# A change to a kernel

A Trainium2 kernel in raw Bass. Each change is traced through the code before it is run; then its result is given, and at the end why.

## The inputs

From the reference program:

~~~python
kernel_name = 'mk_seq_preln_d2_jaxref_r4_1a75cc'
~~~

The reference program's inputs, by name, type and shape:

~~~text
L0_attn_x: float32 [2, 1024, 1024]
L0_attn_wq: float32 [1024, 1024]
L0_attn_wk: float32 [1024, 256]
L0_attn_wv: float32 [1024, 256]
L0_attn_wo: float32 [1024, 1024]
L0_ffn_W_res: float32 [16, 1024]
L0_ffn_W_pre: float32 [4, 1024]
L0_ffn_W_post: float32 [4, 1024]
L0_ffn_H_res_base: float32 [4, 4]
L0_ffn_H_pre_base: float32 [4]
L0_ffn_H_post_base: float32 [4]
L0_ffn_gate: float32 [1]
L0_ffn_W_branch: float32 [256, 256]
L1_attn_Wq: float32 [1024, 1024]
L1_attn_Wk: float32 [1024, 256]
L1_attn_Wv: float32 [1024, 256]
L1_attn_Wo: float32 [1024, 1024]
L1_ffn_W_base: float32 [1024, 1024]
L1_ffn_b_base: float32 [1024]
L1_ffn_W_gate: float32 [8, 1024]
L1_ffn_W_thr: float32 [1024]
L1_ffn_b_thr: float32 [1]
L1_ffn_A_w: float32 [8, 16, 1024]
L1_ffn_B_w: float32 [8, 1024, 16]
~~~

## The kernel

This version passes the check below. Parts that the changes do not touch are left out, as marked.

~~~python
from contextlib import ExitStack, contextmanager
import numpy as np
import concourse.bass as bass
from concourse import mybir
F32 = mybir.dt.float32
F32R = mybir.dt.float32r
BF16 = mybir.dt.bfloat16
ALU = mybir.AluOpType
ACT = mybir.ActivationFunctionType
AX = mybir.AxisListType
P = 128
B, S, D = 2, 1024, 1024
T = B * S
NT = T // P
ST_ = S // P
KC = D // P
HD = 32
NG = 8
GH = 4
BANK = 512
NQC = S // BANK
NX_BUF = 6
NX_AHEAD = 4
LN_EPS = 1e-5
RMS_EPS = 1.1920929e-07
THETA = 10000.0
MASKED = -1e30
N_WCHUNK = 12
ds = bass.ds
# ... lines 30 to 35 stand in the diff
    return max(0, ki * P - qc * BANK)
def score_uses():
    out = []
    for qt in range(ST_):
        for kc in range(qt // 4 + 1):
            n = min(BANK, (qt + 1) * P - kc * BANK)
            m = BANK // n if BANK % n == 0 else 1
            for h in range(0, GH, m):
                out.append((qt, kc, n, tuple(range(h, h + m)), kc == qt // 4))
    return out
USES = score_uses()
SECOND_HALF = [qt for qt, *_ in USES].index(ST_ // 2)
PIECES = 8
def columns(step):
    what, e, _ = step
    n = BANK - unit_offset(e)
    return 2 * max(n, BANK // 2) if what == "ST" else 4 * n
def iteration(full_s=True, proj=True, ahead=False):
    steps = [[("ST", e + 1, 0), ("ST", e + 1, 1), ("PV", e, 0), ("PV", e, 1)] for e in range(NU)]
    steps[-1] = steps[-1][2:]
    after = {step: [] for unit in steps for step in unit}
    first = []
    if proj:
        quarter = lambda c, i: [("P", c, k) for k in range(i * PIECES // 4, (i + 1) * PIECES // 4)]
        first = quarter(0, 0)
        for i, step in enumerate(steps[0][:3]):
# ... lines 62 to 73 left out
        for step in window:
# ... lines 75 to 90 left out
    order = [("ST", 0, 0), ("ST", 0, 1)] + ([("HI", 1), ("LO", 1), ("RS", 1)] if full_s else []) + first
    for unit in steps:
        for step in unit:
            order += [step] + after[step]
    return order + [("NORM", 1)]
def prologue():
    order = []
    for p in range(6):
        for c in range(2):
            for i in range(PIECES):
                order += [("P", p, c, i)]
        if p in VALUES:
            order += [("VT", p, 0), ("VT", p, 1)]
    out, k, n = [], 0, 0
    for step in order:
# ... lines 106 to 118 left out
def bank_plan(order, spare=()):
    last, plan, n, held = {}, {}, 0, None
    for step in order:
        what = step[0]
        if what == "P" and step[-1] == 0:
            held = spare[len([k for k in plan if k[0] == "P"]) % len(spare)] if spare else \
                min((0, 1), key=lambda x: last.get(x, -1))
            plan[step[:-1]] = [None, held, last.get(held, -1)]
        if what == "P" and step[-1] == PIECES - 1:
            plan[step[:-1]][0] = n
            last[held], held = n, None
            n += 1
        if what in ("S", "MT", "VT"):
            bank = min((x for x in (0, 1) if x != held), key=lambda x: last.get(x, -1))
            plan[step] = [n, bank, last.get(bank, -1)]
            last[bank] = n
            n += 1
    return plan, n
def attention(nc, sem, layer, x_in, wqkv, cos_in, sin_in, swap, oT_d):
    kT_d = nc.dram_tensor(f"kT_{layer}", (2, B, NG * HD, S), F32, kind="Internal").ap()
    q_d = nc.dram_tensor(f"q_{layer}", (2, 2, P, S), F32, kind="Internal").ap()
    m_d = nc.dram_tensor(f"rowmax_{layer}", (2, GH * ST_, P), F32, kind="Internal").ap()
    scale = 1.0 / float(np.sqrt(np.float32(HD)))
    s = {n: sem(f"a{layer}_{n}") for n in (
        "const", "table", *(f"xf{i}" for i in range(NX_BUF)), *(f"xl{i}" for i in range(NX_AHEAD)), "stats", "pow", "z_ready", "zT_ready", "zT_hi", "zT_evac",
# ... lines 144 to 150 stand in the diff
    stacked, k_stacked = [[s[f"qs{i}{c}"] for c in range(2)] for i in range(2)], (s["ks0"], s["ks1"])
    QS, KS = 3 * 16, 3 * 16
    ZT0, W0, SH0, R0, E0, PV0, AC0, N0, ST0, DMA0 = 4, 2, 1, 4, 2, 2, 2, 1, 2, 16
    pro, body, body6, body7 = prologue(), iteration(), iteration(proj=False), iteration(False, False)
    ahead7 = iteration(False, False, True)
    plan_pro, U_PRO = bank_plan(pro, spare=(2, 3, 4, 5))
    plan = {id(order): bank_plan(order)[0] for order in (body, body6, body7, ahead7)}
    U_IT, U_IT6 = bank_plan(body)[1], bank_plan(body6)[1]
    U_BATCH = U_PRO + 6 * U_IT + U_IT6 + 1
    RB = 20
    with ExitStack() as ctx:
        def sb(name, shape, dt=F32):
            return ctx.enter_context(nc.sbuf_tensor(f"a{layer}_{name}", shape, dt))
        ident = sb("ident", [P, P])
        identb = sb("identb", [P, P], BF16)
        negmask = sb("negmask", [P, P], BF16)
        ones = sb("ones", [P, HD])
        nhalf = sb("nhalf", [P, 1])
        cos = sb("cos", [P, S])
        sin = sb("sin", [P, S])
        xin = [sb(f"xin{i}", [P, D]) for i in range(2)]
        stat = [sb(f"stat{i}", [P, 2, 6]) for i in range(2)]
        mv = [sb(f"mv{i}", [P, 4]) for i in range(2)]
        xT = [sb(f"xT_{n}", [P, KC, S], F32R) for n in ("hi", "lo")]
        wraw = [sb(f"wraw{i}", [P, KC, P]) for i in range(2)]
        w = [[sb(f"w_{n}{i}", [P, KC, P], F32R) for n in ("hi", "lo")] for i in range(2)]
        rot = [sb(f"rot{i}", [P, BANK]) for i in range(2)]
        swp = [sb(f"swp{i}", [P, BANK]) for i in range(2)]
        stg = [sb(f"stg_{n}", [P, S], F32R) for n in ("hi", "lo")]
        qst = [sb(f"qst{i}", [P, GH, S], F32R) for i in range(2)]
        kst = [sb(f"kst{i}", [P, S], F32R) for i in range(2)]
        vT = sb("vT", [P, S])
        vall = sb("vall", [P, ST_, NG * HD])
        vg = [sb(f"vg{i}", [P, ST_, HD]) for i in range(2)]
        prob = [sb(f"prob{i}", [P, GH, BANK]) for i in range(2)]
        mx = sb("mx", [P, 2, GH * ST_])
        mT = sb("mT", [GH * ST_, P])
        pvs = sb("pvs", [P, BANK])
        dens = sb("dens", [P, BANK])
        oT = [sb(f"oT{i}", [P, BANK]) for i in range(2)]
        pst = ctx.enter_context(nc.psum_tensor(f"a{layer}_pst", [P, 2, 2, BANK], F32))
        psh = ctx.enter_context(nc.psum_tensor(f"a{layer}_psh", [P, 2, BANK], F32))
        ppv = ctx.enter_context(nc.psum_tensor(f"a{layer}_ppv", [P, BANK], F32))
# ... lines 194 to 199 stand in the diff
        def bank(i):
            return psh[:, i, :] if i < 2 else pst[:, (i - 2) // 2, i % 2, :]
        def pst_banks(k, half):
# ... lines 203 to 208 stand in the diff
            batch(B - 1, True)
        def over_groups(b, eng, group, last):
            u0 = 1 + b * U_BATCH + U_PRO
            with eng.Fori(0, NG // 2 - 1) as j:
                for par in range(2):
                    group(body, b, j * 2 + par, j, par, u0 + (j * 2 + par) * U_IT)
            group(body6, b, NG - 2, NG // 2 - 1, 0, u0 + 6 * U_IT)
            group(body7 if last else ahead7, b, NG - 1, NG // 2 - 1, 1, u0 + 6 * U_IT + U_IT6)
        @block.sync
        def _(sp):
            def load_w(n, chunk, par):
                sp.wait_ge(s["w_ready"], n + 1)
                sp.dma_start(wraw[par][:, :, :], wqkv[chunk]).then_inc(w_loaded[par], 16)
            def store_k(b, p):
                sp.wait_ge(s["q_lo"], b * RB + 2 * p + 2)
                for part in range(2):
                    sp.dma_start(kT_d[part, ds(b, 1), p * P:(p + 1) * P, :].rearrange("o p n -> p (o n)"),
                                 stg[part][:, :].bitcast(F32)).then_inc(s["k_out"], 16)
            def stack_queries(u, par, c):
                cols = slice(c * BANK, (c + 1) * BANK)
                for part in range(2):
                    sp.dma_start(q_d[par, part, :, cols], stg[part][:, cols].bitcast(F32)).then_inc(s["q_out"], 16)
                sp.wait_ge(s["q_out"], (u + 1) * 32)
                for row, part in enumerate((0, 1, 0)):
                    sp.dma_start(qst[par][row * HD:(row + 1) * HD, :, cols].bitcast(F32),
                                 q_d[par, part, :, cols].rearrange("(h p) n -> p h n", p=HD))\
                        .then_inc(stacked[par][c], 16)
            def stack_keys(b, g, par):
                for row, part in enumerate((0, 0, 1)):
                    src = kT_d[part, ds(b, 1), ds(g * HD, HD), :].rearrange("o p n -> p (o n)")
                    sp.dma_start(kst[par][row * HD:(row + 1) * HD, :].bitcast(F32), src).then_inc(k_stacked[par], 16)
            def row_max(b, g, par):
                n = b * NG + g
# ... lines 242 to 246 left out
            def store_o(b, g, qc):
                sp.wait_ge(s["norm_done"], N0 + (b * NG + g) * 2 + qc + 1)
                sp.dma_start(oT_d[ds(g, 1), :, ds(b * ST_ + qc * 4, 4), :].rearrange("o p t n -> p (o t) n"),
                             oT[qc][:, :].rearrange("p (t n) -> p t n", n=P)).then_inc(o_stored[qc], 16)
            def group(order, b, g, gh, par, u):
                n = b * NG + g
                for what, k, *_ in order:
                    if what == "WL":
                        load_w(b * N_WCHUNK + g + 8, g + 8, par)
                    if what == "RS" and k == 0:
                        sp.wait_ge(s["st_ready"], ST0 + (n * NU + CHUNK_END[0]) * 2 + 2)
                        sp.wait_ge(s["q_lo"], b * RB + 4 + (g + 2) * 2 + 1)
                        stack_queries(b * 2 * NG + (g + 2) * 2, par, 0)
                    if what == "RK":
                        sp.wait_ge(s["st_ready"], ST0 + n * 2 * NU + 2 * NU)
                        sp.sem_inc(s["sp_turn"], 1)
                        stack_keys(b, g + 2, par)
                    if what == "RS" and k == 1:
                        sp.wait_ge(s["q_lo"], b * RB + 4 + (g + 1) * 2 + 2)
                        stack_queries(b * 2 * NG + (g + 1) * 2 + 1, 1 - par, 1)
                    if what == "MT":
                        row_max(b, g + 1, 1 - par)
                    if what == "NORM":
                        store_o(b, g, k)
                    if what == "XL":
# ... lines 272 to 277 stand in the diff
                        sp.dma_start(x_next[k % NX_AHEAD], x_in[ds((b + 1) * S + k * P, P), :])\
                            .then_inc(x_loaded[k % NX_AHEAD], 16)
            for credited in (s["m_out"], *o_stored):
                sp.sem_inc(credited, DMA0)
            for k in range(ST_):
                if k == NX_BUF:
                    load_w(0, 0, 0)
                    sp.dma_start(cos[:, :], cos_in).then_inc(s["table"], 16)
                    sp.dma_start(sin[:, :], sin_in).then_inc(s["table"], 16)
                    load_w(1, 1, 1)
                if k >= NX_BUF:
                    sp.wait_ge(s["zT_ready"], ZT0 + (k - NX_BUF) * 2 + 2)
                sp.dma_start(xbuf[k % NX_BUF], x_in[k * P:(k + 1) * P, :]).then_inc(x_first[k % NX_BUF], 16)
            def batch(b, last):
                sp.wait_ge(s["zT_ready"], ZT0 + (b + 1) * 2 * ST_)
                sp.sem_inc(s["sp_turn"], 1)
                for p in range(2, 8):
                    load_w(b * N_WCHUNK + p, p, p % 2)
                    if p in (2, 3):
                        store_k(b, p - 2)
                    if p in (4, 7):
                        g = p // 7
                        sp.wait_ge(s["k_out"], b * 64 + 64)
                        sp.sem_inc(s["sp_turn"], 1)
                        sp.wait_ge(s["st_ready"], ST0 + b * NG * 2 * NU)
                        sp.sem_inc(s["sp_turn"], 1)
# ... lines 304 to 306 left out
                        for c in range(2 - g):
                            sp.wait_ge(s["q_lo"], b * RB + 4 + 2 * g + c + 1)
                            stack_queries(b * 2 * NG + g * 2 + c, g, c)
                over_groups(b, sp, group, last)
            batches(sp, batch)
            for qc in range(NQC):
                sp.wait_ge(o_stored[qc], DMA0 + 16 * B * NG)
            for par in range(2):
                sp.wait_ge(w_loaded[par], 16 * (B * N_WCHUNK // 2 + 1))
        @block.gpsimd
        def _(pool):
            def reciprocal_deviation(tile, k):
                pool.wait_ge(s["stats"], tile + 1)
                pool.tensor_tensor(mv[k % 2][:, 3:4], mv[k % 2][:, 2:3], nhalf[:, :], ALU.pow).then_inc(s["pow"], 1)
            def copy_v(b, g, par):
                pool.sem_inc(s["pool_turn"], 1)
                pool.tensor_copy(vg[par][:, :, :], vall[:, :, ds(g * HD, HD)]).then_inc(s["vg_ready"], 1)
            def group(order, b, g, gh, par, u):
                n = b * NG + g
                for what, e, *half in order:
                    if what == "ST" and half == [1] and e in DIAGONAL:
                        off = unit_offset(e)
                        pool.wait_ge(s["exp_done"], E0 + (n * NU + e) * 2 + 2)
                        pool.sem_inc(s["pool_turn"], 1)
                        blk = prob[e % 2][:, :, off:off + P]
# ... lines 332 to 337 stand in the diff
                    pool.wait_ge(s["pv_done"], PV0 + n * NU + NU)
                    copy_v(b, g + 2, par)
            pool.memset(ident[:, :], 0.0)
            pool.memset(negmask[:, :], 0.0)
            pool.memset(ones[:, :], 1.0)
            pool.memset(nhalf[:, :], -0.5)
            pool.drain()
            for i in range(2):
                pool.memset(kst[i][96:97, :].bitcast(F32), -1.0)
            pool.drain()
            pool.affine_select(out=ident[:, :], in_=ident[:, :], compare_op=ALU.not_equal, fill=1.0, base=0,
                               pattern=[[-1, P]], channel_multiplier=1)
            pool.affine_select(out=negmask[:, :], in_=negmask[:, :], compare_op=ALU.is_ge, fill=MASKED, base=0,
                               pattern=[[-1, P]], channel_multiplier=1)
            pool.drain()
            pool.tensor_copy(identb[:, :], ident[:, :])
            pool.drain().then_inc(s["const"], 1)
            for k in range(ST_):
                reciprocal_deviation(k, k)
            def batch(b, last):
                pool.wait_ge(s["v_ready"], b * 4 + 4)
                copy_v(b, 0, 0)
                copy_v(b, 1, 1)
                over_groups(b, pool, group, last)
            batches(pool, batch)
        @block.scalar
        def _(act):
            def w_hi(n, half_n, par):
                act.wait_ge(w_loaded[par], half_n * 16 + 16)
                act.wait_ge(s["roped"], 2 * n + 2)
                act.activation(w[par][0][:, :, :], wraw[par][:, :, :], ACT.Copy).then_inc(s["w_hi"], 1)
            def xT_hi(tile, k, banks):
                for half in range(2):
                    act.wait_ge(s["zT_ready"], ZT0 + tile * 2 + half + 1)
                    act.activation(xT[0][:, 4 * half:4 * half + 4, k * P:(k + 1) * P],
                                   banks(k, half).rearrange("p (k n) -> p k n", n=P), ACT.Copy).then_inc(s["zT_hi"], 1)
            def part_hi(n, c):
                act.wait_ge(s["roped"], R0 + 2 * n + c + 1)
                act.activation(stg[0][:, c * BANK:(c + 1) * BANK], rot[c][:, :], ACT.Copy).then_inc(s["q_hi"], 1)
            def group(order, b, g, gh, par, u):
                n = b * NG + g
                for what, k, *part in order:
                    if what == "ST":
                        off = unit_offset(k)
# ... lines 382 to 389 stand in the diff
                        act.wait_ge(s["pv_done"], PV0 + n * NU + k + 1)
                        act.wait_ge(s["norm_done"], q + 1)
                        act.copy(pvs[:, :], ppv[:, :]).then_inc(s["acc_copied"], 1)
                        act.copy(dens[:, :], pden[:, :]).then_inc(s["acc_copied"], 1)
                    if what == "WS":
                        w_hi(b * N_WCHUNK + g + 7, b * 6 + gh + 3 + par, 1 - par)
                    if what == "XC":
                        xT_hi((b + 1) * ST_ + k, k, psh_banks)
                    if what == "HI" and k == 0:
                        act.wait_ge(stacked[1 - par][0], (b * 4 + gh + par + 1) * QS)
                        part_hi(b * N_WCHUNK + g + 6, 0)
                    if what == "HI" and k == 1:
                        act.wait_ge(stacked[par][1], (b * 4 + gh + 1) * QS)
                        part_hi(b * N_WCHUNK + g + 5, 1)
            act.drain().then_inc(s["exp_done"], E0)
            act.drain().then_inc(s["acc_copied"], AC0)
            for k in range(ST_):
                xT_hi(k, k, pst_banks)
                if k == 1:
                    w_hi(0, 0, 0)
            def batch(b, last):
                for p in range(6):
                    w_hi(b * N_WCHUNK + p + 1, b * 6 + (p + 1) // 2, (p + 1) % 2)
                    if p == 1:
# ... lines 414 to 424 left out
        def _(dve):
# ... lines 426 to 429 left out
            def statistics(buf, k):
# ... lines 431 to 435 left out
                dve.tensor_scalar(mv[k % 2][:, 2:3], mv[k % 2][:, 1:2], LN_EPS, None, ALU.add)\
# ... lines 437 to 447 left out
            def rotate(u, at, c):
# ... lines 449 to 455 left out
                dve.tensor_tensor(rot[c][:, :], rot[c][:, :], swp[c][:, :], ALU.add).then_inc(s["roped"], 1)
# ... lines 457 to 468 left out
            def max_rows(u, at):
                dve.tensor_tensor(mx_hq[0][:, :, 4:], mx_hq[0][:, :, 4:], mx_hq[1][:, :, 4:], ALU.max)\
                    .then_inc(s["mx_ready"], 1)
                dve.wait_ge(s["sh_ready"], u + 1)
                dve.tensor_copy(mT[:, :], psh[0:GH * ST_, at, 0:P]).then_inc(s["sh_free"], 1)
                dve.drain().then_inc(s["mT_ready"], 1)
            def group(order, b, g, gh, par, u):
                n = b * NG + g
                for step in order:
                    what, k = step[:2]
                    if what == "P" and step[-1] == PIECES - 1:
                        i, at, _ = plan[id(order)][step[:-1]]
                        rotate(u + i, at, 0 if k == "next" else k)
                    if what == "S":
                        i, at, _ = plan[id(order)][step]
                        maximum(u + i, at, k)
                    if what == "MT":
                        i, at, _ = plan[id(order)][step]
                        dve.drain()
                        dve.wait_ge(s["m_out"], DMA0 + (n + 1) * 16)
                        max_rows(u + i, at)
                    if what == "XS":
                        i = k % NX_AHEAD
                        dve.wait_ge(x_loaded[i], (b * (ST_ // NX_AHEAD) + k // NX_AHEAD) * 16 + 16)
                        statistics(x_next[i], k)
                    if what == "XN":
# ... lines 495 to 500 stand in the diff
                        w_lo(b * N_WCHUNK + g + 7, 1 - par)
                    if what == "NORM":
                        q = n * 2 + k
                        dve.drain()
                        dve.wait_ge(s["acc_copied"], AC0 + 2 * q + 2)
                        dve.reciprocal(dens[:, :], dens[:, :])
                        dve.drain()
                        dve.wait_ge(o_stored[k], DMA0 + n * 16)
                        dve.tensor_tensor(oT[k][:, :], pvs[:, :], dens[:, :], ALU.mult).then_inc(s["norm_done"], 1)
            dve.drain().then_inc(s["zT_evac"], ZT0)
            dve.drain().then_inc(s["w_ready"], W0)
            dve.drain().then_inc(s["sh_free"], SH0)
            dve.drain().then_inc(s["roped"], R0)
            dve.drain().then_inc(s["norm_done"], N0)
            for k in range(ST_ + 2):
                if k < ST_:
                    dve.wait_ge(x_first[k % NX_BUF], k // NX_BUF * 16 + 16)
                    statistics(xbuf[k % NX_BUF], k)
                if 1 <= k <= ST_:
                    normalise(k - 1, xbuf[(k - 1) % NX_BUF], k - 1)
                if k >= 2:
                    xT_lo(k - 2, k - 2, pst_banks)
                if k == 3:
                    w_lo(0, 0)
            dve.wait_ge(s["table"], 32)
            rotate(0, 0, 0)
            def batch(b, last):
                w_lo(b * N_WCHUNK + 1, 1)
                for step in pro:
                    what, p = step[:2]
                    if what == "P":
# ... lines 532 to 544 left out
                        if c == 1 and p not in VALUES:
                            for h in range(2 if p < 5 else 1):
                                part_lo(b * RB + 2 * LO_ORDER.index(p) + h, h)
# ... lines 548 to 557 left out
                    if what == "MT":
                        i, at, _ = plan_pro[step]
                        dve.drain()
                        dve.wait_ge(s["m_out"], DMA0 + b * NG * 16)
# ... lines 562 to 565 left out
        def _(pe):
            def project(n, u, where, par, c, piece):
# ... lines 568 to 573 left out
                for i in range(piece * step, (piece + 1) * step):
                    k, a, x = passes[i]
                    mm = pe.matmul(bank(at), w[par][a][:, k, :], xT[x][:, k, c * BANK:(c + 1) * BANK],
                                   start=(i == 0), stop=(i == len(passes) - 1))
                if piece == PIECES - 1:
                    mm.then_inc(s["sh_ready"], 1)
# ... lines 580 to 587 left out
            def row_scores(u, where, par, k):
# ... lines 589 to 591 left out
                for i, h in enumerate(heads):
                    mm = pe.matmul(psh[:, at, i * n:(i + 1) * n], qst[par][0:96, h, qt * P:(qt + 1) * P],
                                   kst[par][0:96, kc * BANK:kc * BANK + n], start=True, stop=not last,
                                   skip_group_check=True)
                    if last:
                        mm = pe.matmul(psh[:, at, (i + 1) * n - P:(i + 1) * n], identb[:, :], negmask[:, :],
                                       start=False, stop=True, skip_group_check=True)
                mm.then_inc(s["sh_ready"], 1)
            def transpose_max(n, u, where):
# ... lines 601 to 603 left out
                pe.transpose(psh[0:GH * ST_, at, 0:P], mx[:, 0, :], ident[:, :]).then_inc(s["sh_ready"], 1)
            def group(order, b, g, gh, par, u):
                n = b * NG + g
                for step in order:
                    what, k = step[:2]
                    if what == "XT":
                        if k == 0:
                            pe.wait_ge(s["sh_free"], SH0 + u)
                            pe.sem_inc(s["pe_turn"], 1)
                        x_transposes((b + 1) * ST_ + k, k, x_next[k % NX_AHEAD], psh_banks, 2)
                    if what == "P" and k == "next":
                        if step[-1] == 0:
                            pe.wait_ge(s["zT_evac"], ZT0 + (b + 2) * 2 * ST_)
                            pe.sem_inc(s["pe_turn"], 1)
                        project((b + 1) * N_WCHUNK, u, plan[id(order)][step[:-1]], 0, 0, step[-1])
                    elif what == "P":
                        project(b * N_WCHUNK + g + 6, u, plan[id(order)][step[:-1]], par, k, step[-1])
                    if what == "S":
# ... lines 622 to 625 left out
                        row_scores(u, plan[id(order)][step], 1 - par, k)
                    if what == "MT":
                        transpose_max(n + 1, u, plan[id(order)][step])
                    if what == "ST":
                        qc, ki = UNITS[k]
                        half = step[2]
                        off = min(unit_offset(k), BANK // 2)
                        if k == 0 and half == 0:
                            pe.wait_ge(max_row[par], (b * 4 + gh + 1) * 16)
                        pe.wait_ge(s["exp_done"], (n * NU + k) * 2 + half + 1)
                        for hh in range(2):
                            mm = pe.matmul(pst[:, half, hh, off:], kst[par][0:97, ki * P:(ki + 1) * P],
                                           qst[par][0:97, 2 * half + hh, qc * BANK + off:(qc + 1) * BANK],
                                           start=True, stop=True)
                        mm.then_inc(s["st_ready"], 1)
                    if what == "PV":
                        qc, ki = UNITS[k]
                        off = unit_offset(k)
                        part = step[2]
                        if part == 0:
                            if k == 0:
                                pe.wait_ge(s["vg_ready"], n + 1)
                            if k in DIAGONAL:
                                pe.wait_ge(s["mask_done"], n * len(DIAGONAL) + DIAGONAL.index(k) + 1)
                            else:
# ... lines 651 to 661 stand in the diff
            pe.sem_inc(s["pv_done"], PV0)
            pe.sem_inc(s["st_ready"], ST0)
            for k in range(ST_):
                x_transposes(k, k, xbuf[k % NX_BUF], pst_banks, 4)
                if k >= ST_ // 2:
                    if k == ST_ // 2:
                        pe.wait_ge(s["zT_evac"], ZT0 + ST_)
                    for i in range(2 * PIECES // ST_):
                        project(0, 0, (0, 0, -1), 0, 0, (k - ST_ // 2) * 2 * PIECES // ST_ + i)
            def batch(b, last):
                pe.wait_ge(s["exp_done"], E0 + b * NG * NU * 2)
                pe.sem_inc(s["pe_turn"], 1)
                pe.wait_ge(s["zT_evac"], ZT0 + (b + 1) * 2 * ST_)
                pe.sem_inc(s["pe_turn"], 1)
                for step in pro:
                    what, p = step[:2]
                    u = 1 + b * U_BATCH
                    if what == "P":
                        project(b * N_WCHUNK + p, u, plan_pro[step[:-1]], p % 2, step[2], step[3])
                    if what == "VT":
                        _, at, prev = plan_pro[step]
                        c = step[2]
                        if c == 0:
                            pe.wait_ge(s["roped"], R0 + (b * N_WCHUNK + p) * 2 + 2)
# ... lines 686 to 696 left out
                    if what == "MT":
                        transpose_max(b * NG, u, plan_pro[step])
                pe.wait_ge(s["sh_free"], SH0 + 1 + b * U_BATCH + U_PRO)
                pe.sem_inc(s["pe_turn"], 1)
                over_groups(b, pe, group, last)
            batches(pe, batch)
def output_projection(nc, sem, layer, oT_d, wo, x_in, x_out):
    s = {n: sem(f"o{layer}_{n}") for n in (
        *(f"wl{k}" for k in range(KC)), "w_hi", "w_lo", "ol0", "ol1", "o_hi", "o_lo", "x0", "x1", "mm", "sum", "st0", "st1")}
# ... lines 706 to 709 left out
    with ExitStack() as ctx:
        def sb(name, shape, dt=F32):
            return ctx.enter_context(nc.sbuf_tensor(f"o{layer}_{name}", shape, dt))
        wraw = [sb(f"wraw{k}", [P, D]) for k in range(KC)]
        w = [sb(f"w_{n}", [P, KC, D], F32R) for n in ("hi", "lo")]
        oraw = [sb(f"oraw{i}", [P, NG, 2 * P]) for i in range(2)]
        o = [[sb(f"o_{n}{i}", [P, NG, 2 * P], F32R) for n in ("hi", "lo")] for i in range(2)]
        xres = [sb(f"xres{i}", [P, D]) for i in range(2)]
        pout = ctx.enter_context(nc.psum_tensor(f"o{layer}_pout", [P, 2, 2, BANK], F32))
        block = ctx.enter_context(nc.Block())
        @block.sync
        def _(sp):
# ... lines 722 to 727 left out
            for i in range(2):
                sp.sem_inc(stored[i], DMA0)
# ... lines 730 to 751 left out
        def _(act):
            def o_hi(i, i_half, par):
                act.wait_ge(o_loaded[par], i_half * 16 + 16)
                act.wait_ge(s["mm"], M0 - 4 + i * 4)
# ... lines 756 to 766 left out
        def _(dve):
# ... lines 768 to 779 left out
            def turn(j, more):
                for q in range(4):
# ... lines 782 to 786 left out
                    for half in range(2):
                        cols = slice(half * BANK, (half + 1) * BANK)
                        dve.wait_ge(s["mm"], M0 + (j * 4 + q) * 2 + half + 1)
                        dve.tensor_tensor(xres[q % 2][:, cols], xres[q % 2][:, cols], pout[:, q % 2, half, :],
                                          ALU.add).then_inc(s["sum"], 1)
# ... lines 792 to 795 left out
        def _(pe):
            pe.sem_inc(s["mm"], M0)
            def turn(j, first=False):
                for q in range(4):
# ... lines 800 to 807 left out
                    for products in groups:
                        pe.wait_ge(s["sum"], (j * 4 + q) * 2 + products[-1][1] + 1)
                        for i, (k, half, a, x) in enumerate(products):
                            if len(groups) == 1 and i % 6 == 0:
                                pe.wait_ge(s["w_lo"], k + 1)
                            mm = pe.matmul(pout[:, q % 2, half, :], o[par][a][:, k, (q % 2) * P:(q % 2 + 1) * P],
                                           w[x][:, k, half * BANK:(half + 1) * BANK],
                                           start=(k == 0 and (a, x) == (0, 0)), stop=(k == KC - 1 and a == 1),
                                           skip_group_check=True)
                            if k == KC - 1 and a == 1:
                                mm.then_inc(s["mm"], 1)
# ... lines 819 to 821 left out
NS = 4
C = D // NS
NL = NS * NS + 2 * NS
SINKHORN_ITERS = 50
TAU = 0.1
def mixing_layer(nc, sem, oT_d, wo, x_in, w24, base24, gate, w_branch, x_out):
    s = {n: sem(f"h_{n}") for n in (
        "const", "small", *(f"wl{k}" for k in range(KC)), "w_hi", "w_lo", "ol0", "ol1", "o_hi", "o_lo", "x0", "x1", "mm", "sum",
# ... lines 830 to 835 left out
    with ExitStack() as ctx:
        def sb(name, shape, dt=F32):
            return ctx.enter_context(nc.sbuf_tensor(f"h_{name}", shape, dt))
# ... lines 839 to 842 left out
        oraw = sb("oraw", [P, 2, NG, P])
        o = sb("o", [P, 2, 2, NG, P], F32R)
# ... lines 845 to 866 left out
        pout = ctx.enter_context(nc.psum_tensor("h_pout", [P, 2, BANK], F32))
        pz = ctx.enter_context(nc.psum_tensor("h_pz", [P, 2, BANK], F32))
        plg = ctx.enter_context(nc.psum_tensor("h_plg", [P, 2, BANK], F32))
        ppre = ctx.enter_context(nc.psum_tensor("h_ppre", [P, BANK], F32))
        py = ctx.enter_context(nc.psum_tensor("h_py", [P, BANK], F32))
# ... lines 872 to 887 left out
        def _(sp):
# ... lines 889 to 897 left out
            for i in range(2):
                sp.sem_inc(x_loaded[i], DMA0)
# ... lines 900 to 933 left out
        def _(act):
            def o_hi(t, j, par):
                act.wait_ge(o_loaded[par], j * 16 + 16)
                act.wait_ge(s["mm"], 2 * t + 2)
# ... lines 938 to 977 left out
            act.wait_ge(s["mm"], M0 + 2 * NT)
# ... lines 979 to 1005 left out
        def _(dve):
# ... lines 1007 to 1019 left out
            def turn(t, j, par, first, last):
# ... lines 1021 to 1023 left out
                for half in range(2):
                    cols = x[:, ds(t, 1), half * BANK:(half + 1) * BANK].rearrange("p o n -> p (o n)")
                    dve.wait_ge(s["mm"], M0 + 2 * t + half + 1)
                    dve.tensor_tensor(cols, cols, pout[:, half, :], ALU.add).then_inc(s["sum"], 1)
# ... lines 1028 to 1034 left out
                dve.tensor_scalar(mvt[par][:, 2:3], mvt[par][:, 1:2], LN_EPS, None, ALU.add).then_inc(s["stats"], 1)
# ... lines 1036 to 1049 left out
            dve.tensor_scalar(rms_e[:, :], rms_e[:, :], RMS_EPS, None, ALU.add).then_inc(s["rms_in"], 1)
# ... lines 1051 to 1055 left out
            dve.tensor_tensor(lg[:, :, :], lg[:, :, :], base[:, :].unsqueeze(1).broadcast_to([P, NT, NL]), ALU.add)
# ... lines 1057 to 1069 left out
            dve.tensor_reduce(r64[:, :, :], lines(e, "row"), AX.X, ALU.add)\
                .then_inc(s["e_in"], 1)
            dve.wait_ge(s["gate"], 1)
            dve.tensor_scalar(g[:, 2:3], g[:, 1:2], 1.0, None, ALU.add)
# ... lines 1074 to 1076 left out
            dve.tensor_scalar(g[:, 3:4], g[:, 2:3], -1.0, 1.0, ALU.mult, ALU.add)
# ... lines 1078 to 1084 left out
            dve.tensor_reduce(sums[:, :, :], pp[:, :, :, :], AX.X, ALU.add)
# ... lines 1086 to 1090 left out
            def normalise(axis):
                dve.drain()
                dve.tensor_reduce(r64[:, :, :], lines(m, axis), AX.X, ALU.add)
# ... lines 1094 to 1105 left out
            dve.tensor_scalar(diag, diag, g[:, 3:4], None, ALU.add)
# ... lines 1107 to 1110 left out
            with dve.Fori(0, NT // 2) as j:
                for par in range(2):
                    t = j * 2 + par
                    for n in range(NS):
                        zn = z_all[:, ds(t, 1), n * C:(n + 1) * C].rearrange("p o n -> p (o n)")
                        for i in range(HALF, NS):
                            dve.scalar_tensor_tensor(stream(t, i), zn, m[:, ds(t, 1), i * NS + n], stream(t, i),
                                                     ALU.mult, ALU.add)
                        dve.drain()
                    for i in range(HALF, NS):
                        dve.scalar_tensor_tensor(stream(t, i), tile(y_all, t), pp[:, ds(t, 1), 1, i], stream(t, i),
                                                 ALU.mult, ALU.add)
                    dve.wait_ge(s["mix"], MI0 + t + 1)
                    cols = x[:, ds(t, 1), 0:HALF * C].rearrange("p o n -> p (o n)")
                    dve.tensor_tensor(cols, cols, pout[:, par, 0:HALF * C], ALU.add)
                    dve.drain().then_inc(s["mixed"], 1)
        @block.tensor
        def _(pe):
            def project(t, par):
                pe.wait_ge(s["o_lo"], L0 + t + 1)
                for half in range(2):
                    pe.wait_ge(s["sum"], 2 * t + half + 1)
                    passes = [(k, a, b) for k in range(KC) for a, b in ((0, 0), (0, 1), (1, 0))]
                    for i, (k, a, b) in enumerate(passes):
                        mm = pe.matmul(pout[:, half, :], o[:, par, a, k, :], w[:, b, k, half * BANK:(half + 1) * BANK],
                                       start=(i == 0), stop=(i == len(passes) - 1))
                    mm.then_inc(s["mm"], 1)
# ... lines 1138 to 1145 left out
            def logits(t, par):
                pe.wait_ge(s["read"], t + 1)
                pe.wait_ge(s["zT"], ZT0 + 2 * t + 2)
                for k in range(KC):
                    mm = pe.matmul(plg[:, par, 0:NL], zT[par][:, k, :], w24_sb[:, k, :],
                                   start=(k == 0), stop=(k == KC - 1))
                mm.then_inc(s["logit"], 1)
            pe.wait_ge(s["const"], 1)
            pe.sem_inc(s["mm"], M0)
            pe.sem_inc(s["zT_ready"], ZR0)
            pe.sem_inc(s["logit"], LG0)
            pe.sem_inc(s["pre_ready"], PR0)
            pe.sem_inc(s["y_ready"], YR0)
            pe.sem_inc(s["mix"], MI0)
            pe.wait_ge(s["o_lo"], L0 + 1)
            for k in range(KC):
                pe.wait_ge(s["w_lo"], k + 1)
                for half in range(2):
                    for i, (a, b) in enumerate(((0, 0), (0, 1), (1, 0))):
                        mm = pe.matmul(pout[:, half, :], o[:, 0, a, k, :], w[:, b, k, half * BANK:(half + 1) * BANK],
                                       start=(k == 0 and i == 0), stop=(k == KC - 1 and i == 2),
                                       skip_group_check=True)
                    if k == KC - 1:
                        mm.then_inc(s["mm"], 1)
# ... lines 1170 to 1181 left out
            with pe.Fori(0, NT) as t:
# ... lines 1183 to 1185 left out
                for c in range(C // P):
                    for n in range(NS):
                        mm = pe.matmul(ppre[:, c * P:(c + 1) * P], z[0][:, n * C + c * P:n * C + (c + 1) * P],
                                       dg[0][:, n, :], start=(n == 0), stop=(n == NS - 1))
                mm.then_inc(s["pre_ready"], 1)
                pe.wait_ge(s["y"], t + 1)
                pe.wait_ge(s["preT"], PT0 + t + 1)
                for k in range(C // P):
                    mm = pe.matmul(py[:, 0:C], preT[:, k, :], wb[:, k, :], start=(k == 0), stop=(k == C // P - 1))
                mm.then_inc(s["y_ready"], 1)
            pe.wait_ge(s["y"], Y0 + NT)
            with pe.Fori(0, NT // 2) as j:
                for par in range(2):
                    t = j * 2 + par
                    pe.wait_ge(s["mixed"], t + 1)
                    for i in range(HALF):
                        for n in range(NS + 1):
# ... lines 1203 to 1206 left out
                            mm = pe.matmul(pout[:, par, i * C:(i + 1) * C], dg[par][:, i * (NS + 1) + n, :], rhs,
                                           start=(n == 0), stop=(n == NS), skip_group_check=True)
                    mm.then_inc(s["mix"], 1)
NE, NR = 8, 16
ER = NE * NR
NX = 256
# ... lines 1213 to 1215 left out
def expert_ffn(nc, sem, x_in, w_base, w_small, w_b, bias, b_thr, x_out):
# ... lines 1217 to 1224 left out
    with ExitStack() as ctx:
        def sb(name, shape, dt=F32):
            return ctx.enter_context(nc.sbuf_tensor(f"e_{name}", shape, dt))
# ... lines 1228 to 1247 left out
        pex = ctx.enter_context(nc.psum_tensor("e_pex", [P, 2, BANK], F32))
        pout = ctx.enter_context(nc.psum_tensor("e_pout", [P, 2, 2, BANK], F32))
# ... lines 1250 to 1261 left out
        def _(sp):
# ... lines 1263 to 1268 left out
            for q in range(4):
                sp.sem_inc(stored[q], DMA0)
# ... lines 1271 to 1288 left out
        def _(pool):
# ... lines 1290 to 1298 left out
            def add_bias(t, q):
                pool.wait_ge(s["z"], t + 1)
                pool.tensor_tensor(x[q][:, :], x[q][:, :], bias_sb[:, :], ALU.add).then_inc(s["xb"], 1)
# ... lines 1302 to 1313 left out
        def _(act):
# ... lines 1315 to 1320 left out
            for i, (_, n, dst) in enumerate(W):
# ... lines 1322 to 1336 left out
        def _(dve):
# ... lines 1338 to 1340 left out
            def statistics(t, par, q, jq):
# ... lines 1342 to 1347 left out
                dve.tensor_scalar(mv[par][:, 2:3], mv[par][:, 1:2], LN_EPS, None, ALU.add).then_inc(s["stats"], 1)
# ... lines 1349 to 1359 left out
            def experts(t, par):
# ... lines 1361 to 1363 left out
                dve.tensor_scalar(lg[:, NE:], logits[:, NE:], thr_b[:, :], -1.0, ALU.add, ALU.mult)
# ... lines 1365 to 1367 left out
                dve.tensor_reduce(sc[:, 0:1], ge[:, 0:NE], AX.X, ALU.add)
                dve.tensor_scalar(sc[:, 1:2], ge[:, NE:], 1.0, None, ALU.add)
# ... lines 1370 to 1378 left out
                dve.tensor_reduce(sc[:, 4:5], ge[:, 0:NE], AX.X, ALU.add)
# ... lines 1380 to 1382 left out
                dve.tensor_tensor(sc[:, 4:5], sc[:, 4:5], sc[:, 5:6], ALU.add)
# ... lines 1384 to 1395 left out
            def finish(t, par, q):
                dve.wait_ge(s["xb"], t + 1)
                for half in range(2):
                    cols = slice(half * BANK, (half + 1) * BANK)
                    dve.wait_ge(s["out"], 2 * t + half + 1)
                    dve.tensor_tensor(x[q][:, cols], x[q][:, cols], pout[:, par, half, :], ALU.add)\
# ... lines 1402 to 1407 left out
            for i, (_, n, dst) in enumerate(W):
# ... lines 1409 to 1427 left out
        def _(pe):
# ... lines 1429 to 1437 left out
            def products(t, par, last=False, first=False):
# ... lines 1439 to 1443 left out
                for k in range(KC):
                    for a, b in THREE:
                        mm = pe.matmul(pex[:, par, 0:NX], zT[par][a][:, k, :], wsmall[b][:, k, :],
                                       start=(n == 0), stop=(n == 3 * KC - 1))
                        n += 1
                mm.then_inc(s["ex"], 1)
# ... lines 1450 to 1467 left out
                for half in range(2):
                    for n, (a, b) in enumerate(THREE):
                        mm = pe.matmul(pout[:, par, half, :], hwT[a][:, :], wexp[b][:, half * BANK:(half + 1) * BANK],
                                       start=False, stop=(n == 2))
                    mm.then_inc(s["out"], 1)
            pe.wait_ge(s["const"], 1)
            pe.sem_inc(s["zT_ready"], ZR0)
# ... lines 1475 to 1491 left out
def build(nc, x, wqkv, rope, wo, ffn0, ffn1, out):
# ... lines 1493 to 1495 left out
    oT_d = [scratch(f"oT_{i}", (NG, P, NT, P)) for i in range(2)]
    swaps = [[i ^ 1 for i in range(HD)], [(i + HD // 2) % HD for i in range(HD)]]
# ... lines 1498 to 1507 left out
def rope_tables(pair_of, sign_of):
    freq = (1.0 / np.float32(THETA) ** (np.arange(0, HD, 2, dtype=np.float32) / np.float32(HD))).astype(np.float32)
    ang = np.outer(freq[pair_of], np.arange(S, dtype=np.float32)).astype(np.float32)
    cos, sin = np.cos(ang).astype(np.float32), (np.sin(ang) * sign_of[:, None]).astype(np.float32)
    return np.tile(cos, (GH, 1)), np.tile(sin, (GH, 1))
# ... lines 1513 to 1515 left out
def laid_out(a):
    i = np.arange(HD)
    rope = [rope_tables(i // 2, np.where(i % 2 == 0, -1, 1).astype(np.float32)),
            rope_tables(i % (HD // 2), np.where(i < HD // 2, -1, 1).astype(np.float32))]
# ... lines 1520 to 1554 left out
~~~

## The check

Each version is built for the chip and then run in the instruction-level simulator with its race detector on. The run must end, and the outputs must be finite and agree with the reference within bounds. A version can fail by a data race, a semaphore race, a deadlock, NaN or inf, wrong values, a read of memory that it has not written, or a refusal by the build. The simulator fills memory that was never written with NaN and refuses most reads of bytes that still belong to an earlier tile.

## Change 1, to the kernel above

~~~diff
--- before.py
+++ after.py
@@ -30,6 +30,9 @@
 UNITS = [(qc, ki) for qc in range(NQC) for ki in range(4 * qc + 4)]
 NU = len(UNITS)
 DIAGONAL = [e for e, (qc, ki) in enumerate(UNITS) if ki >= 4 * qc]
+FIRST_FULL = UNITS.index((1, 0))
+ADDED = [e for e, (qc, ki) in enumerate(UNITS) if qc == 1 and 1 <= ki <= 3]
+SUMMED_AT = UNITS.index((1, 5))
 CHUNK_END = [e for e, (qc, ki) in enumerate(UNITS) if ki == 4 * qc + 3]
 def unit_offset(e):
     qc, ki = UNITS[e]
@@ -144,7 +147,7 @@
         "wl0", "wl1", "w_hi", "w_ready", "sh_ready", "sh_free", "roped", "q_hi", "q_lo", "v_ready",
         "k_out", "q_out", "qs00", "qs01", "qs10", "qs11", "ks0", "ks1", "mx_ready", "mT_ready", "m_out", "mr0", "mr1", "st_ready",
         "exp_done", "mask_done", "pv_done", "acc_copied", "norm_done", "vg_ready", "os0", "os1",
-        "pool_turn", "sp_turn", "pe_turn")}
+        "pool_added", "dve_added", "pool_turn", "act_turn", "dve_turn", "sp_turn", "pe_turn")}
     x_first, x_loaded = [s[f"xf{i}"] for i in range(NX_BUF)], [s[f"xl{i}"] for i in range(NX_AHEAD)]
     w_loaded = (s["wl0"], s["wl1"])
     max_row, o_stored = (s["mr0"], s["mr1"]), (s["os0"], s["os1"])
@@ -194,6 +197,7 @@
         pden = ctx.enter_context(nc.psum_tensor(f"a{layer}_pden", [P, BANK], F32))
         xbuf = [x[:, :] for x in xin] + [p[:, 2 * i:2 * i + 2, :].rearrange("p h n -> p (h n)")
                                          for p in prob for i in range(2)]
+        acc = [x[:, :].rearrange("p (h n) -> p h n", n=BANK) for x in xin]
         x_next = [x[:, :] for x in xin] + [vT[:, :], wraw[0][:, :, :].rearrange("p k n -> p (k n)")]
         mx_hq = [mx[:, i, :].rearrange("p (h q) -> p h q", q=ST_) for i in range(2)]
         block = ctx.enter_context(nc.Block())
@@ -203,6 +207,10 @@
             return pst[:, k % 2, half, :]
         def psh_banks(k, half):
             return psh[:, half, :]
+        def exps(order, e, half):
+            if order is not ahead7 and e == FIRST_FULL:
+                return acc[half]
+            return prob[e % 2][:, 2 * half:2 * half + 2, :]
         def batches(eng, batch):
             with eng.Fori(0, B - 1) as b:
                 batch(b, False)
@@ -272,6 +280,8 @@
                         if k == 0:
                             sp.wait_ge(s["w_ready"], W0 + (b + 1) * N_WCHUNK + 1)
                             sp.sem_inc(s["sp_turn"], 1)
+                            sp.wait_ge(s["pv_done"], PV0 + n * NU)
+                            sp.sem_inc(s["sp_turn"], 1)
                         if k >= NX_AHEAD:
                             sp.wait_ge(s["zT_ready"], ZT0 + ((b + 1) * ST_ + k - NX_AHEAD) * 2 + 2)
                             sp.sem_inc(s["sp_turn"], 1)
@@ -332,6 +342,16 @@
                         pool.affine_select(out=blk, in_=blk, compare_op=ALU.is_ge, fill=0.0, base=0,
                                            pattern=[[0, GH], [1, P]], channel_multiplier=-1)\
                             .then_inc(s["mask_done"], 1)
+                    if what == "ST" and half == [1] and e in ADDED and order is not ahead7:
+                        pool.wait_ge(s["exp_done"], E0 + (n * NU + e) * 2 + 2)
+                        if e == ADDED[0]:
+                            pool.sem_inc(s["pool_turn"], 1)
+                            pool.wait_ge(s["pv_done"], PV0 + n * NU + FIRST_FULL + 1)
+                        else:
+                            pool.sem_inc(s["pool_turn"], 1)
+                            pool.wait_ge(s["pool_added"], (b * (NG - 1) + g) * len(ADDED) + ADDED.index(e))
+                        pool.sem_inc(s["pool_turn"], 1)
+                        pool.tensor_tensor(acc[0], acc[0], exps(order, e, 0), ALU.add).then_inc(s["pool_added"], 1)
                     if what == "XS":
                         reciprocal_deviation((b + 1) * ST_ + e, e)
                 if order is body:
@@ -382,8 +402,12 @@
                         half = part[0]
                         if half == 0:
                             act.wait_ge(s["pv_done"], n * NU + k + 1)
+                        if k - 2 in ADDED and order is not ahead7:
+                            adds = (b * (NG - 1) + g) * len(ADDED) + ADDED.index(k - 2) + 1
+                            act.wait_ge((s["pool_added"], s["dve_added"])[half], adds)
+                            act.sem_inc(s["act_turn"], 1)
                         act.wait_ge(s["st_ready"], ST0 + (n * NU + k) * 2 + half + 1)
-                        act.activation(prob[k % 2][:, 2 * half:2 * half + 2, off:], pst[:, half, :, off:],
+                        act.activation(exps(order, k, half)[:, :, off:], pst[:, half, :, off:],
                                        ACT.Exp, scale=scale).then_inc(s["exp_done"], 1)
                     if what == "PV" and part == [1] and k in CHUNK_END:
                         q = n * 2 + CHUNK_END.index(k)
@@ -495,6 +519,15 @@
                         normalise((b + 1) * ST_ + k, x_next[k % NX_AHEAD], k)
                     if what == "XC":
                         xT_lo((b + 1) * ST_ + k, k, psh_banks)
+                    if what == "PV" and step[2] == 1 and k in ADDED and order is not ahead7:
+                        if k == ADDED[0]:
+                            dve.wait_ge(s["pv_done"], PV0 + n * NU + FIRST_FULL + 1)
+                        else:
+                            dve.wait_ge(s["dve_added"], (b * (NG - 1) + g) * len(ADDED) + ADDED.index(k))
+                        dve.sem_inc(s["dve_turn"], 1)
+                        dve.wait_ge(s["exp_done"], E0 + (n * NU + k) * 2 + 2)
+                        dve.sem_inc(s["dve_turn"], 1)
+                        dve.tensor_tensor(acc[1], acc[1], exps(order, k, 1), ALU.add).then_inc(s["dve_added"], 1)
                     if what == "LO":
                         part_lo(b * RB + 4 + (g + 2 - k) * 2 + k, k)
                     if what == "WS":
@@ -651,11 +684,27 @@
                                 pe.wait_ge(s["exp_done"], E0 + (n * NU + k) * 2 + 2)
                             if ki == 0:
                                 pe.wait_ge(s["acc_copied"], (n * 2 + qc) * 2 + 2)
-                        acc, lhs = ((ppv, vg[par][:, ki, :]), (pden, ones[:, :]))[part]
-                        for h in range(GH):
-                            mm = pe.matmul(acc[h * HD:(h + 1) * HD, off:], lhs, prob[k % 2][:, h, off:],
-                                           start=(ki == 0), stop=(ki == 4 * qc + 3), skip_group_check=True)
-                        if part == 1:
+                        if part == 0:
+                            for h in range(GH):
+                                mm = pe.matmul(ppv[h * HD:(h + 1) * HD, off:], vg[par][:, ki, :],
+                                               exps(order, k, h // 2)[:, h % 2, off:],
+                                               start=(ki == 0), stop=(ki == 4 * qc + 3), skip_group_check=True)
+                        held = order is not ahead7 and k in (FIRST_FULL, *ADDED)
+                        first_den = (ki == 4 if order is not ahead7 and qc == 1 else ki == 0)
+                        if part == 1 and not held:
+                            for h in range(GH):
+                                mm = pe.matmul(pden[h * HD:(h + 1) * HD, off:], ones[:, :], prob[k % 2][:, h, off:],
+                                               start=first_den, stop=(ki == 4 * qc + 3), skip_group_check=True)
+                        if part == 1 and k == SUMMED_AT and order is not ahead7:
+                            adds = (b * (NG - 1) + g + 1) * len(ADDED)
+                            pe.wait_ge(s["pool_added"], adds)
+                            pe.sem_inc(s["pe_turn"], 1)
+                            pe.wait_ge(s["dve_added"], adds)
+                            pe.sem_inc(s["pe_turn"], 1)
+                            for h in range(GH):
+                                mm = pe.matmul(pden[h * HD:(h + 1) * HD, :], ones[:, :], acc[h // 2][:, h % 2, :],
+                                               start=False, stop=False, skip_group_check=True)
+                        if part == (0 if held else 1):
                             mm.then_inc(s["pv_done"], 1)
             pe.wait_ge(s["const"], 1)
             pe.sem_inc(s["zT_ready"], ZT0)
~~~

### Trace

1. Diff, in order.
- New constants: `FIRST_FULL`, `ADDED`, `SUMMED_AT`.
- Four semaphores per layer: `pool_added`, `dve_added`, `act_turn`, `dve_turn`.
- `acc`: views of `xin[0]`, `xin[1]` as [P, 2, 512] F32.
- `exps`: unit 4 goes to `acc`, other units to `prob`.
- SP at `XL` k=0: extra wait on `pv_done`.
- Pool: adds half 0 of the `ADDED` units into `acc[0]`.
- ACT: waits for the adds, exp destination through `exps`.
- DVE: adds half 1 into `acc[1]`.
- PE: PV split, denominators for units 4..7 deferred, `pv_done` moved, extra matmuls into `pden`.

2. Constants. `UNITS` has qc 0 at e=0..3 and qc 1 at e=4..11, so NU=12. `FIRST_FULL`=4, `ADDED`=[5,6,7], `SUMMED_AT`=9, `DIAGONAL`=0..3 and 8..11. `unit_offset` is max(0, ki*128-512) for qc 1, so it is 0 for e=4..8 and 128 for e=9. The exps of units 4..7 fill all 512 columns, so every `acc` element is written before the first add.

3. Shapes and legality. `xin[i]` is [P, 1024] F32, rearranged to h=2, n=512. `exps(order, e, half)` is [P, 2, 512] for units 5..7, matching `acc`. Both add operands are SBUF F32 starting at partition 0, so Pool touches no PSUM and DVE has no quadrant mismatch. In PE, `exps(order, k, h // 2)[:, h % 2, off:]` names head h as before. The old local `acc, lhs =` is removed, so `acc` now resolves to the outer list.

4. Are the add counts right across batches? `over_groups` uses `ahead7` for g=7 when not last. Batch 0 therefore has 7 adding groups, 21 adds, and batch 1 has 8. The base `(b * (NG - 1) + g) * 3` gives 0 at b=0 g=0, 18 at b=0 g=6, 21 at b=1 g=0 and 42 at b=1 g=7. The final SUM wait is (7+7+1)*3=45, equal to the total 21+24. Each semaphore has one incrementing engine, so no foreign increment can meet a wait.

5. Can `acc[0]` be added to too early? Unit 4's exp is followed by unit 5's on the strict FIFO ACT. Pool waits `exp_done` ≥ 2+(12n+5)*2+2, which is unit 5 half 1, and hence unit 4. PE also reads `acc` in PV 4; Pool waits `PV0 + n * NU + FIRST_FULL + 1`, its completion. For e=6 and 7, `pool_added` ≥ base+1 and base+2 order the read-modify-write chain. DVE has the same pair of waits and its own `dve_added` chain, so its same-engine read-after-write has the semaphore that the Trainium skill's VectorE page demands.

6. `pv_done` count. Held units 4..7 increment after part 0, the others after part 1: still 12 per group. For unit 9, `mm` is the last extra matmul, so its increment covers the reads of `acc`. Matmuls complete in program order, as the Trainium skill's TensorE page states.

7. May ACT overwrite `prob` before the adders read it? At k=7, 8, 9 it waits base+1, +2, +3: half 0 on `pool_added`, half 1 on `dve_added`. These are exactly the readers of units 5, 6, 7. PV part 0 of k-2 is covered by `pv_done` ≥ 12n+k+1 with PV0=2. At k=6 the slot `prob[0]` was last used by unit 2, because unit 4 moved away; `pv_done` covers that.

8. May ACT overwrite `acc` at unit 4 of the next group? It waits `pv_done` ≥ 12n+5, which means 12n+3 real units are done, including unit 9 of group n-1. PE waited on both add semaphores before those matmuls, so the adders' writes are ordered as well.

9. `xin` sharing with the x tiles. First batch: ACT runs `xT_hi` for all eight tiles, waiting `zT_ready`, before its group code. Tiles 0, 1, 6, 7 in `xin` are thus transposed already. At the batch boundary, SP waits `PV0 + n * NU` with n=8b+7, so all of group 6 is done, its `acc` matmuls included; k=1 follows on the same queue. `ahead7` itself leaves `acc` alone in `exps`. ACT's `XC` waits on `zT_ready` precede the next `acc` write. The placement of `XL` and `XC` within the orders is in left-out lines; the `ahead=` argument and the (b+1) indices fit `ahead7` alone.

10. PSUM. For qc 1 outside `ahead7`, `first_den` is ki==4, offset 0, so `start=True` clears and writes all 512 columns in each quadrant of `pden`. Nothing wrote `pden` in units 4..7. Unit 9 adds the sum over `[..., :]` with `start=False`, over bits set at unit 8. Was ACT's copy of chunk 0 finished? PE waited `acc_copied` ≥ (2n+1)*2+2 at unit 4 part 0, before unit 8 on the same engine. The denominator is units 4..7 through `acc` plus 8..11 directly: each once. `ahead7` keeps start at ki==0 and direct sums.

11. Deadlock? The order is ST(e+1), PV(e). Pool's add of unit 5 sits at ST(5,1) but needs PV(4,0), which waits only for exp 4 and `acc_copied`, on no later Pool result. DVE's add of unit 5 sits at PV(5,1), before ST(7), where ACT needs it. PE's ST(7) needs exp 6, which waits on no add. The mask of unit 8 follows add 7, which needs exp 7, which needs add 5. The SUM at PV(9,1) needs adds placed at ST(7,1) and PV(7,1). Each dependency points backward. SP's new wait names a group whose PVs PE issues before `ahead7` begins, and nothing in those PVs needs the `XL` loads.

12. Adjacent waits. ACT at half 0 has `pv_done`, the add wait, then `act_turn`, then `st_ready` and the activation. At most two waits precede an instruction, as with `pv_done` and `norm_done` before `act.copy`. Elsewhere the turn increments separate them.

13. Semaphore budget. The attention list goes from 53 to 57 names, 114 for two layers, plus 20 for the output projection. The lists of the other two stages are partly left out, so the total cannot be formed. SBUF does not grow.

14. Weighing. Counts, buffer reuse, accumulation start and ordering all close. The riskiest new access is the reuse of `xin` as `acc` against the next batch's loads; `sp.wait_ge(s["pv_done"], PV0 + n * NU)` closes it. What remains is the semaphore total and the hidden step placement. The forecast is that the version should pass.

Verdict before the run: it passes the check (chance of passing: 86 in 100).

### Result

The version passed the check. It also gave the right result on a Trainium2 chip.

## Why change 1 passed

A near version failed with a data race:

~~~text
RaceCondition: Single-core race (core 0)
READ(a0_xin0) without proper synchronization with prior op WRITE(a0_xin0) which is Pool instruction #29, but this READ is only synchronized with Pool instructions through #28.
Prior Instruction I-766 :  PL TensorTensor out=[dt.float32@a0_xin0_set:[[1024, 128], [1, 1024]]] in=[dt.float32@a0_xin0_set:[[1024, 128], [1, 1024]], dt.float32@a0_prob1_set:[[2048, 128], [1, 1024]]] op=AluOpType.add  update:S[a0_pool_added]++1
[cut]
~~~

From that version to this one:

~~~diff
--- before.py
+++ after.py
@@ -348,4 +348,7 @@
                             pool.sem_inc(s["pool_turn"], 1)
                             pool.wait_ge(s["pv_done"], PV0 + n * NU + FIRST_FULL + 1)
+                        else:
+                            pool.sem_inc(s["pool_turn"], 1)
+                            pool.wait_ge(s["pool_added"], (b * (NG - 1) + g) * len(ADDED) + ADDED.index(e))
                         pool.sem_inc(s["pool_turn"], 1)
                         pool.tensor_tensor(acc[0], acc[0], exps(order, e, 0), ALU.add).then_inc(s["pool_added"], 1)
@@ -520,5 +523,7 @@
                         if k == ADDED[0]:
                             dve.wait_ge(s["pv_done"], PV0 + n * NU + FIRST_FULL + 1)
-                            dve.sem_inc(s["dve_turn"], 1)
+                        else:
+                            dve.wait_ge(s["dve_added"], (b * (NG - 1) + g) * len(ADDED) + ADDED.index(k))
+                        dve.sem_inc(s["dve_turn"], 1)
                         dve.wait_ge(s["exp_done"], E0 + (n * NU + k) * 2 + 2)
                         dve.sem_inc(s["dve_turn"], 1)
~~~

The add into `acc` is a read-modify-write repeated for units 5, 6 and 7, so each add reads what the one before wrote. On Pool, `pool.wait_ge(s["pool_added"], (b * (NG - 1) + g) * len(ADDED) + ADDED.index(e))` holds adds 6 and 7 until 1 and 2 adds of the group have completed. DVE does the same with `dve_added`. These thresholds survive the group without adds: batch 1 starts at 21.

The near version lacks both chain waits. Its message names a Pool TensorTensor that writes `a0_xin0`, with `a0_prob1` as second input, and a read ordered only through Pool instruction #28, not #29. `acc[0]` is `xin[0]`, and `prob[1]` holds units 5 and 7. The reader is cut off; likely it is the add of unit 6 after that of unit 5, because PE's later read waits on `pool_added`.

If so, the checker wants a wait even between two Pool instructions. The Trainium skill's GPSIMD page describes the chip hazard only for partitions that a different core wrote, and both adds cover the same partitions from start 0. For DVE, its VectorE page says the DRAIN does not make a same-engine read-after-write safe. The near version on a chip, and a DVE-only omission, are not run.

The trace in hindsight. Step 5 decided it: it named both add chains and the waits that order them, exactly the lines the near version lacks.

Step 12 is false in "Elsewhere the turn increments separate them". In PE at PV part 0 with k=0, `vg_ready`, `mask_done` and `acc_copied` are three waits in a row with no increment between them; those lines are unchanged.

Step 11's "Each dependency points backward" is also false, by the step's own first case: Pool's add at ST(5,1) waits for PV(4,0), which comes later in the order. There is still no cycle, because PV(4,0) needs no add and no later Pool result.

The other numbers recount correctly: 21+24=45 adds, 12 `pv_done` increments per group, 57 names per attention call.

Step 9 rested partly on left-out lines for where `XL` and `XC` stand, and step 13 could not form the semaphore total. The pass settles both for this build: the semaphores fit and no race was found on `xin`.

To carry over. When a change accumulates in place over several instructions of Pool or DVE, check that each add waits on the completion count of the previous add or stands behind an explicit drain, and that such a count stays right across groups that skip the adds.
